# Macaron block: rotary attention between two quantised half-step feed-forward passes

A Trainium2 kernel in raw Bass, and a series of changes to it. Each change is traced through the code, then its result is given.

The kernel pipelines NB sequences through four stages: A is the first feed-forward and the attention layernorm, B the projections with rotary and high/low splits, C the softmax attention, and D the output projection with the second feed-forward. One step `s` runs A on sequence `s + 2`, B on `s + 1`, C on `s` and D on `s - 1`; the first and last steps are unrolled in Python and the middle ones form a rolled `Fori`. SP moves data, GpSimd does the `pow`, rotary and residual work, ScalarE empties PSUM and takes exponentials, VectorE does statistics and quantisation, and TensorE does matmuls and transposes. All buffers are fixed SBUF and PSUM tensors, and semaphores alone order the engines: `k_pool`, `k_dve`, `k_act` and `k_pe` count the setup, and per-stage semaphores are compared with `cnt`, `prev` and `rounds`. Row `HD` of each `BK[h]` holds ones that add the negated row maximum, kept in row `HD` of `BQ[h]`, to the scores.

## The inputs

The reference program's inputs, by name, type and shape:

~~~text
L0_attn_x: float32 [8, 512, 128]
L0_attn_Wq: float32 [128, 128]
L0_attn_bq: float32 [128]
L0_attn_Wk: float32 [128, 128]
L0_attn_bk: float32 [128]
L0_attn_Wv: float32 [128, 128]
L0_attn_bv: float32 [128]
L0_attn_Wo: float32 [128, 128]
L0_attn_bo: float32 [128]
L0_attn_nrope_freq: float32 [1]
L0_ffn_rhs: float32 [128, 128]
~~~

## The kernel

This version passes the check below.

~~~python
import concourse.bass as bass
from concourse import mybir
from contextlib import ExitStack
import math
F32 = mybir.dt.float32
F32R = mybir.dt.float32r
BF16 = mybir.dt.bfloat16
ALU = mybir.AluOpType
ACT = mybir.ActivationFunctionType
AX = mybir.AxisListType
BASE_FREQUENCY = 10000.0
MIN_L = 1.0 - 17 / 100.0
SDT_L = (BASE_FREQUENCY - MIN_L * BASE_FREQUENCY) * 2.0
INT8_MAX = 127.0
LN_EPS = 1e-5
ROUND = 1.5 * 2.0 ** 23
PI_BELOW = 3.1415925
def macaron_block(nc, x_d, wq_d, bq_d, wk_d, bk_d, wv_d, bv_d, wo_d, bo_d, freq_d, rhs_d, out_d):
    NB, T, E = x_d.shape
    P = 128
    NT = T // P
    HD = 64
    H = E // HD
    HALF = HD // 4
    SCALE = 1.0 / math.sqrt(HD)
    VW = 96
    assert E == P and T == 512 and H == 2
    x_v = x_d.rearrange("b (p t) e -> b p (t e)", p=P)
    out_v = out_d.rearrange("b (p t) e -> b p (t e)", p=P)
    ctx = ExitStack()
    with ctx:
        def sb(name, shape, dt=F32):
            return ctx.enter_context(nc.sbuf_tensor(name, shape, dt))
        def pb(name):
            return ctx.enter_context(nc.psum_tensor(name, [P, 512], F32))
        def sem(name):
            return ctx.enter_context(nc.semaphore(name))
        ident = sb("ident", [P, P])
        ident_r = sb("ident_r", [P, P], F32R)
        ident_b = sb("ident_b", [P, P], BF16)
        ones = sb("ones", [P, P])
        round_c = sb("round_c", [P, 1])
        w_qkv = sb("w_qkv", [P, 3, E])
        w_o = sb("w_o", [P, E])
        b_qk = sb("b_qk", [P, 2, E])
        bv_col = sb("bv_col", [P, 1])
        bv_mat = sb("bv_mat", [P, P])
        bo_row = sb("bo_row", [P, E])
        c_out = sb("c_out", [P, E])
        rhs_sb = sb("rhs_sb", [P, E])
        rhs_t = sb("rhs_t", [P, E])
        rhs_q0 = sb("rhs_q0", [P, E])
        rhs_qt = sb("rhs_qt", [P, E], BF16)
        rhs_q = sb("rhs_q", [P, E], BF16)
        rhs_diag = sb("rhs_diag", [P, E])
        rhs_scale = sb("rhs_scale", [P, E])
        rstat = sb("rstat", [P, 4])
        freq = sb("freq", [P, 1])
        base = sb("base", [P, 4])
        expo = sb("expo", [P, HALF])
        inv_freq = sb("inv_freq", [P, HALF])
        pos = sb("pos", [P, NT, HALF])
        angle = sb("angle", [P, NT, HALF])
        half_angle = sb("half_angle", [P, 2, NT, HALF])
        sines = sb("sines", [P, 2, NT, HALF])
        trig = sb("trig", [P, 2, NT, HALF])
        cos2 = sb("cos2", [P, NT, H, 2, HALF])
        sin2 = sb("sin2", [P, NT, H, 2, HALF])
        half_pow = sb("half_pow", [P, 2 * NT])
        X = sb("X", [P, NB * NT, E])
        f_stats = sb("f_stats", [P, 2 * NT, 6])
        f_mv = sb("f_mv", [P, 2 * NT, 2])
        f_var = sb("f_var", [P, 2 * NT])
        f_rstd = sb("f_rstd", [P, 2 * NT])
        f_xn = sb("f_xn", [P, 2 * NT, E])
        f_amax = sb("f_amax", [P, 2 * NT])
        f_scale = sb("f_scale", [P, 2 * NT])
        f_half = sb("f_half", [P, 2 * NT])
        f_inv = sb("f_inv", [P, 2 * NT])
        f_xs = sb("f_xs", [P, 2 * NT, E])
        f_q = sb("f_q", [P, 2 * NT, E], BF16)
        f_qt = sb("f_qt", [P, 2 * NT, P], BF16)
        f_y = sb("f_y", [P, 2 * NT, E])
        out_sb = sb("out_sb", [P, NT * E])
        a_stats = sb("a_stats", [P, NT, 6])
        a_mv = sb("a_mv", [P, NT, 2])
        a_var = sb("a_var", [P, NT])
        a_rstd = sb("a_rstd", [P, NT])
        a_shift = sb("a_shift", [P, NT])
        a_xn = sb("a_xn", [P, NT, E])
        xnT = sb("xnT", [P, T])
        qk = sb("qk", [P, 2, NT, E])
        rope_c = sb("rope_c", [P, 2, NT * H, 2 * HALF])
        rope_s = sb("rope_s", [P, 2, NT * H, 2, HALF])
        q_hi = sb("q_hi", [P, NT, H, 2, HD], F32R)
        q_lo = sb("q_lo", [P, H, NT, HD + 1], F32R)
        k_hl = sb("k_hl", [P, NT, H, 2, HD], F32R)
        AQ = [sb(f"AQ{h}", [P, T], F32R) for h in range(H)]
        AK = [sb(f"AK{h}", [P, T], F32R) for h in range(H)]
        BQ = [sb(f"BQ{h}", [HD + 1, T], F32R) for h in range(H)]
        BK = [sb(f"BK{h}", [HD + 1, T], F32R) for h in range(H)]
        V = sb("V", [P, NT, H, VW])
        PT = [sb(f"PT{h}", [P, NT, T]) for h in range(H)]
        rsum = sb("rsum", [P, H, NT])
        o_tok = sb("o_tok", [P, NT, H, HD])
        oT = sb("oT", [P, T])
        SM = [pb("SM0"), pb("SM1")]
        ST = [pb("ST0"), pb("ST1")]
        OB = pb("OB")
        M0, M1, M2 = pb("M0"), pb("M1"), pb("M2")
        ld_w = sem("ld_w"); ld_w2 = sem("ld_w2"); ld_w3 = sem("ld_w3")
        x_loaded = sem("x_loaded")
        k_pool = sem("k_pool")
        k_dve = sem("k_dve")
        k_act = sem("k_act")
        k_pe = sem("k_pe")
        f_stats_ok = sem("f_stats_ok"); f_mv_ok = sem("f_mv_ok"); f_var_ok = sem("f_var_ok")
        f_rstd_ok = sem("f_rstd_ok"); f_xn_ok = sem("f_xn_ok"); f_amax_ok = sem("f_amax_ok")
        f_scale_ok = sem("f_scale_ok"); f_half_ok = sem("f_half_ok"); f_inv_ok = sem("f_inv_ok"); f_xs_ok = sem("f_xs_ok")
        f_q_ok = sem("f_q_ok"); f_qtp = sem("f_qtp"); f_qt_ok = sem("f_qt_ok")
        f_mm_a = sem("f_mm_a"); f_mm_d = sem("f_mm_d")
        f_y_a = sem("f_y_a"); f_y_d = sem("f_y_d")
        x1_ok = sem("x1_ok"); a_stats_ok = sem("a_stats_ok"); a_mv_ok = sem("a_mv_ok"); a_var_ok = sem("a_var_ok")
        a_rstd_ok = sem("a_rstd_ok"); a_shift_ok = sem("a_shift_ok"); a_xn_ok = sem("a_xn_ok")
        a_xnTp = sem("a_xnTp"); xnT_ok = sem("xnT_ok")
        x1c_ok = sem("x1c_ok"); q_ps = sem("q_ps"); k_ps = sem("k_ps"); v_ps = sem("v_ps")
        q_ok = sem("q_ok"); k_ok = sem("k_ok"); v_ok = sem("v_ok")
        rope_m = [sem("rope_mq"), sem("rope_mk")]; rope_ok = [sem("rope_q"), sem("rope_k")]
        qhi_ok = sem("qhi_ok"); qlo_ok = sem("qlo_ok"); khi_ok = sem("khi_ok"); klo_ok = sem("klo_ok")
        aq_ps = [sem(f"aq_ps{h}") for h in range(H)]; ak_ps = [sem(f"ak_ps{h}") for h in range(H)]
        aq_ok = [sem(f"aq_ok{h}") for h in range(H)]; ak_ok = [sem(f"ak_ok{h}") for h in range(H)]
        bk_ok = [sem(f"bk_ok{h}") for h in range(H)]
        sm_ps = [sem(f"sm_ps{h}") for h in range(H)]; max_ok = [sem(f"max_ok{h}") for h in range(H)]
        bq_ps = [sem(f"bq_ps{h}") for h in range(H)]; bq_ok = [sem(f"bq_ok{h}") for h in range(H)]
        st_ps = [sem(f"st_ps{h}") for h in range(H)]; exp_ok = [sem(f"exp_ok{h}") for h in range(H)]
        pv_ps = [sem(f"pv_ps{h}") for h in range(H)]
        rsum_ok = [sem(f"rsum_ok{h}") for h in range(H)]; o_ok = [sem(f"o_ok{h}") for h in range(H)]
        oT_ps = sem("oT_ps"); oT_ok = sem("oT_ok"); y_ps = sem("y_ps"); x2_ok = sem("x2_ok")
        res_ok = sem("res_ok"); stored = sem("stored")
        block = ctx.enter_context(nc.Block())
        FIRST, LAST = -2, NB
        LOOP = (2, NB - 2)
        CONST_C, CONST_TRIG = 20, 18
        def runs(stage, s):
            if not isinstance(s, int):
                return True
            return 0 <= s + {"A": 2, "B": 1, "C": 0, "D": -1}[stage] < NB
        def steps(eng, step):
            for s in range(FIRST, LOOP[0]):
                step(s)
            with eng.Fori(*LOOP) as s:
                step(s)
            for s in range(LOOP[1], LAST + 1):
                step(s)
        def cnt(stage, s, n=1):
            done = s + {"A": 3, "B": 2, "C": 1, "D": 0}[stage]
            if isinstance(s, int):
                done = min(max(done, 0), NB)
            return done * n
        def prev(stage, s, n=1):
            return cnt(stage, s - 1, n)
        def rounds(s):
            return s - FIRST + 1
        def after(eng, *users):
            for ran, which, value in users:
                if ran:
                    if not isinstance(value, int) or value > 0:
                        eng.wait_ge(which, value)
                    return
        def apart(eng):
            eng.wait_ge(k_pool, 2)
        def slots(s):
            return (0 if runs("A", s) else NT), (2 * NT if runs("D", s) else NT)
        def tile_of(b, t):
            return X[:, bass.ds(b * NT + t, 1), :]
        def seq(b):
            return X[:, bass.ds(b * NT, NT), :]
        @block.sync
        def _(sp):
            sp.dma_start(freq[:, :], freq_d.rearrange("(a n) -> a n", a=1).broadcast_to([P, 1])).then_inc(ld_w, 16)
            sp.dma_start(rhs_sb[:, :], rhs_d).then_inc(ld_w2, 16)
            sp.dma_start(seq(0).rearrange("p t e -> p (t e)"), x_v[0]).then_inc(x_loaded, 16)
            for i, w in enumerate((wq_d, wk_d, wv_d)):
                sp.dma_start(w_qkv[:, i, :], w).then_inc(ld_w3, 16)
            for i, bias in enumerate((bq_d, bk_d)):
                sp.dma_start(b_qk[:, i, :], bias.rearrange("(a n) -> a n", a=1).broadcast_to([P, E])).then_inc(ld_w3, 16)
            sp.dma_start(w_o[:, :], wo_d).then_inc(ld_w3, 16)
            sp.dma_start(bv_col[:, :], bv_d.rearrange("(n a) -> n a", a=1)).then_inc(ld_w3, 16)
            sp.dma_start(bo_row[:, :], bo_d.rearrange("(a n) -> a n", a=1).broadcast_to([P, E])).then_inc(ld_w3, 16)
            for b in range(1, NB):
                sp.wait_ge(x_loaded, 16 * b)
                sp.dma_start(seq(b).rearrange("p t e -> p (t e)"), x_v[b]).then_inc(x_loaded, 16)
            def step(s):
                if runs("B", s):
                    for h in range(H):
                        sp.wait_ge(ak_ok[h], cnt("B", s))
                        sp.wait_ge(st_ps[h], cnt("C", s, NT))
                        sp.dma_start(BK[h][0:HD, :].bitcast(F32), AK[h][0:HD, :].bitcast(F32)).then_inc(bk_ok[h], 16)
                if runs("D", s):
                    sp.wait_ge(res_ok, cnt("D", s))
                    dst = out_v[bass.ds(s - 1, 1)].rearrange("b p n -> (b p) n")
                    sp.dma_start(dst, out_sb[:, :]).then_inc(stored, 16)
            steps(sp, step)
            sp.wait_ge(stored, 16 * NB)
        @block.gpsimd
        def _(pool):
            g = nc.gpsimd
            g.memset(ident[:, :], 0.0).then_inc(k_pool, 1)
            pool.wait_ge(k_pool, 1)
            g.affine_select(out=ident[:, :], in_=ident[:, :], compare_op=ALU.not_equal, fill=1.0,
                            base=0, pattern=[[-1, P]], channel_multiplier=1).then_inc(k_pool, 1)
            g.iota(pos[:, :, :], pattern=[[1, NT], [0, HALF]], base=0, channel_multiplier=NT,
                   allow_small_or_imprecise_dtypes=True).then_inc(k_pool, 1)
            g.iota(expo[:, :], pattern=[[-1, HALF]], base=0, channel_multiplier=0,
                   allow_small_or_imprecise_dtypes=True).then_inc(k_pool, 1)
            g.memset(half_pow[:, :], -0.5).then_inc(k_pool, 1)
            g.memset(q_lo[:, :, :, :].bitcast(F32), 0.0).then_inc(k_pool, 1)
            g.memset(V[:, :, :, HD:VW], 1.0).then_inc(k_pool, 1)
            def layernorm_rstd(rstd, var, n0, n1, var_ok, rstd_ok, count):
                pool.wait_ge(var_ok, count)
                g.tensor_tensor(rstd[:, n0:n1], var[:, n0:n1], half_pow[:, n0:n1], ALU.pow).then_inc(rstd_ok, 1)
            def inverse_frequencies():
                pool.wait_ge(k_dve, 6)
                g.tensor_tensor(inv_freq[:, :], base[:, 3:4].broadcast_to([P, HALF]), expo[:, :], ALU.pow).then_inc(k_pool, 1)
            def step(s):
                lo, hi = slots(s)
                if s == FIRST if isinstance(s, int) else False:
                    inverse_frequencies()
                if runs("D", s) or runs("A", s):
                    layernorm_rstd(f_rstd, f_var, lo, hi, f_var_ok, f_rstd_ok, rounds(s))
                if runs("B", s):
                    pool.wait_ge(a_xn_ok, cnt("B", s))
                    if isinstance(s, int) and s == -1:
                        pool.wait_ge(k_dve, CONST_C)
                    g.tensor_tensor(seq(s + 1), seq(s + 1), c_out[:, :].unsqueeze(1).broadcast_to([P, NT, E]),
                                    ALU.add).then_inc(x1c_ok, 1)
                    for i, (ready, m_ok, r_ok) in enumerate(((q_ok, rope_m[0], rope_ok[0]), (k_ok, rope_m[1], rope_ok[1]))):
                        v = qk[:, i, :, :].rearrange("p t (h s c) -> p (t h) s c", h=H, s=2)[:, :, 1, :]
                        v2 = v.rearrange("p n (s c) -> p n s c", s=2)
                        sin_v = sin2[:, :, :, :, :].rearrange("p t h s c -> p (t h) s c")
                        pool.wait_ge(ready, cnt("B", s))
                        if isinstance(s, int) and s == -1 and i == 0:
                            pool.wait_ge(k_dve, CONST_TRIG)
                        g.tensor_tensor(rope_c[:, i], v, cos2[:, :, :, :, :].rearrange("p t h s c -> p (t h) (s c)"), ALU.mult).then_inc(m_ok, 1)
                        for j in range(2):
                            g.tensor_tensor(rope_s[:, i, :, j, :], v2[:, :, 1 - j, :], sin_v[:, :, j, :], ALU.mult).then_inc(m_ok, 1)
                        pool.wait_ge(m_ok, cnt("B", s, 3))
                        g.tensor_tensor(v, rope_c[:, i], rope_s[:, i].rearrange("p n s c -> p n (s c)"), ALU.add).then_inc(r_ok, 1)
                    q_v = qk[:, 0, :, :].rearrange("p t (h d) -> p t h d", h=H)
                    k_v = qk[:, 1, :, :].rearrange("p t (h d) -> p t h d", h=H)
                    apart(pool)
                    pool.wait_ge(rope_ok[0], cnt("B", s))
                    after(pool, (True, aq_ps[1], prev("B", s)))
                    g.tensor_scalar(q_hi[:, :, :, :, :].rearrange("p t h s d -> p (t h) s d"),
                                    qk[:, 0, :, :].rearrange("p t (h d) -> p (t h) d", h=H).unsqueeze(2).broadcast_to([P, NT * H, 2, HD]),
                                    1.0, 0.0, ALU.mult, ALU.add).then_inc(qhi_ok, 1)
                    apart(pool)
                    pool.wait_ge(rope_ok[1], cnt("B", s))
                    after(pool, (True, ak_ps[1], prev("B", s)))
                    g.tensor_scalar(k_hl[:, :, :, 0, :], k_v, 1.0, 0.0, ALU.mult, ALU.add).then_inc(khi_ok, 1)
                    pool.wait_ge(qhi_ok, cnt("B", s))
                    if isinstance(s, int) and s == -1:
                        pool.wait_ge(k_pool, 6)
                    after(pool, (True, bq_ps[1], cnt("C", s)))
                    g.tensor_tensor(q_lo[:, :, :, 0:HD].rearrange("p h t d -> p t h d"), q_v,
                                    q_hi[:, :, :, 0, :].bitcast(F32), ALU.subtract).then_inc(qlo_ok, 1)
                    pool.wait_ge(khi_ok, cnt("B", s))
                    g.tensor_tensor(k_hl[:, :, :, 1, :], k_v, k_hl[:, :, :, 0, :].bitcast(F32), ALU.subtract).then_inc(klo_ok, 1)
                if runs("A", s):
                    pool.wait_ge(f_y_a, cnt("A", s))
                    g.tensor_tensor(seq(s + 2), f_y[:, 0:NT, :], seq(s + 2), ALU.add).then_inc(x1_ok, 1)
                if runs("D", s):
                    pool.wait_ge(f_y_d, cnt("D", s))
                    after(pool, (True, stored, prev("D", s, 16)))
                    g.tensor_tensor(out_sb[:, :].rearrange("p (t e) -> p t e", t=NT), f_y[:, NT:2 * NT, :], seq(s - 1),
                                    ALU.add).then_inc(res_ok, 1)
                if runs("A", s):
                    layernorm_rstd(a_rstd, a_var, 0, NT, a_var_ok, a_rstd_ok, cnt("A", s))
            steps(pool, step)
        @block.scalar
        def _(act):
            a = nc.scalar
            act.wait_ge(ld_w, 16)
            a.activation(base[:, 0:1], freq[:, :], ACT.Exp, scale=-1.0).then_inc(k_act, 1)
            act.wait_ge(k_dve, 8)
            a.activation(sines[:, :, :, :], half_angle[:, :, :, :], ACT.Sin).then_inc(k_act, 1)
            def step(s):
                if runs("D", s):
                    act.wait_ge(oT_ps, cnt("D", s))
                    after(act, (True, y_ps, prev("D", s)))
                    a.activation(oT[:, :], M0[:, :], ACT.Copy).then_inc(oT_ok, 1)
                for h in range(H):
                    if runs("C", s):
                        act.wait_ge(bq_ps[h], cnt("C", s))
                        after(act, (True, st_ps[h], prev("C", s, NT)))
                        a.activation(BQ[h][:, :], M1[0:HD + 1, :], ACT.Copy).then_inc(bq_ok[h], 1)
                        for kt in range(NT):
                            act.wait_ge(st_ps[h], prev("C", s, NT) + kt + 1)
                            if kt == 0:
                                after(act, (True, pv_ps[h], prev("C", s)))
                            a.activation(PT[h][:, kt, :], ST[kt % 2][:, :], ACT.Exp, scale=SCALE).then_inc(exp_ok[h], 1)
                lo, hi = slots(s)
                act.wait_ge(f_qtp, rounds(s))
                a.activation(f_qt[:, lo:hi, :], M1[:, :].bitcast(BF16)[:, lo * P:hi * P].rearrange("p (t n) -> p t n", n=P),
                             ACT.Copy).then_inc(f_qt_ok, 1)
                if runs("B", s):
                    act.wait_ge(v_ps, cnt("B", s))
                    a.activation(V[:, :, :, 0:HD], M1[:, :].rearrange("p (t h d) -> p t h d", t=NT, h=H), ACT.Copy).then_inc(v_ok, 1)
                    for h in range(H):
                        act.wait_ge(aq_ps[h], cnt("B", s))
                        a.activation(AQ[h][:, :], (SM[0], M0)[h][:, :], ACT.Copy).then_inc(aq_ok[h], 1)
                        act.wait_ge(ak_ps[h], cnt("B", s))
                        after(act, (True, bk_ok[h], prev("B", s, 16)))
                        a.activation(AK[h][:, :], (SM[1], M2)[h][:, :], ACT.Copy).then_inc(ak_ok[h], 1)
                if runs("A", s):
                    act.wait_ge(a_shift_ok, cnt("A", s))
                    after(act, (True, a_xnTp, prev("A", s)))
                    for t in range(NT):
                        last = a.activation(a_xn[:, t:t + 1, :], tile_of(s + 2, t), ACT.Identity, bias=a_shift[:, t:t + 1], scale=a_rstd[:, t:t + 1])
                    last.then_inc(a_xn_ok, 1)
                    act.wait_ge(a_xnTp, cnt("A", s))
                    after(act, (True, v_ps, cnt("B", s)))
                    a.activation(xnT[:, :], M1[:, :], ACT.Copy).then_inc(xnT_ok, 1)
            steps(act, step)
        @block.vector
        def _(dve):
            v = nc.vector
            n = [0]
            def const(ins):
                n[0] += 1
                ins.then_inc(k_dve, 1)
                dve.wait_ge(k_dve, n[0])
            dve.wait_ge(k_pool, 2)
            const(v.tensor_copy(ident_r[:, :], ident[:, :]))
            const(v.tensor_copy(ident_b[:, :], ident[:, :]))
            for h in range(H):
                v.memset(BK[h][HD:HD + 1, :].bitcast(F32), 1.0)
            const(v.memset(ones[:, :], 1.0))
            dve.wait_ge(k_act, 1)
            dve.wait_ge(k_pool, 4)
            const(v.tensor_scalar(base[:, 1:2], base[:, 0:1], 1.0, None, ALU.add))
            v.tensor_scalar(expo[:, :], expo[:, :], 1.0 / HALF, None, ALU.mult)
            const(v.reciprocal(base[:, 2:3], base[:, 1:2]))
            const(v.tensor_scalar(base[:, 3:4], base[:, 2:3], SDT_L, MIN_L * BASE_FREQUENCY, ALU.mult, ALU.add))
            def rotary_angles():
                dve.wait_ge(k_pool, 8)
                const(v.tensor_tensor(angle[:, :, :], pos[:, :, :], inv_freq[:, :].unsqueeze(1).broadcast_to([P, NT, HALF]), ALU.mult))
                v.tensor_scalar(half_angle[:, 0], angle[:, :, :], math.pi / (T - 1), PI_BELOW, ALU.mult, ALU.min)
                const(v.tensor_scalar(half_angle[:, 1], angle[:, :, :], -math.pi / (T - 1), math.pi / 2, ALU.mult, ALU.add))
            def ffn_weight():
                dve.wait_ge(k_pe, 1)
                const(v.tensor_copy(rhs_t[:, :], M0[:, 0:E]))
                const(v.tensor_reduce(rstat[:, 0:1], rhs_t[:, :], AX.X, ALU.max, apply_absolute_value=True))
                const(v.tensor_scalar(rstat[:, 1:2], rstat[:, 0:1], 1e-12, 1.0 / INT8_MAX, ALU.max, ALU.mult))
                const(v.reciprocal(rstat[:, 2:3], rstat[:, 1:2]))
                v.tensor_scalar(rhs_diag[:, :], ident[:, :], rstat[:, 1:2], None, ALU.mult)
                const(v.tensor_scalar(rhs_q0[:, :], rhs_t[:, :], rstat[:, 2:3], None, ALU.mult))
                const(v.tensor_scalar(rhs_qt[:, :], rhs_q0[:, :], ROUND, -ROUND, ALU.add, ALU.add))
                dve.wait_ge(k_pe, 2)
                const(v.tensor_copy(rhs_q[:, :], M1[:, 0:E // 2].bitcast(BF16)))
                dve.wait_ge(k_pe, 3)
                const(v.tensor_copy(rhs_scale[:, :], M2[:, 0:E]))
            def rotary_tables():
                dve.wait_ge(k_act, 2)
                v.tensor_tensor(trig[:, 0], sines[:, 0], sines[:, 0], ALU.mult)
                const(v.tensor_tensor(trig[:, 1], sines[:, 0], sines[:, 1], ALU.mult))
                for h in range(H):
                    for j in range(2):
                        v.tensor_scalar(cos2[:, :, h, j, :], trig[:, 0], -2.0, 1.0, ALU.mult, ALU.add)
                        last = v.tensor_scalar(sin2[:, :, h, j, :], trig[:, 1], (-2.0, 2.0)[j], None, ALU.mult)
                const(last)
            def output_constant():
                dve.wait_ge(ld_w3, 16 * 8)
                const(v.tensor_scalar(bv_mat[:, :], ones[:, :], bv_col[:, 0:1], None, ALU.mult))
                dve.wait_ge(k_pe, 4)
                const(v.tensor_tensor(c_out[:, :], M0[:, 0:E], bo_row[:, :], ALU.add))
            rotary_angles()
            ffn_weight()
            def row_max(s, h):
                for qt in range(NT):
                    dve.wait_ge(sm_ps[h], prev("C", s, NT) + qt + 1)
                    v.tensor_reduce(q_lo[:, h, qt, HD:HD + 1], SM[qt % 2][:, :], AX.X, ALU.max, negate=True).then_inc(max_ok[h], 1)
            def normalise(s, h):
                ob = OB[:, 0:NT * VW].rearrange("p (t c) -> p t c", c=VW)
                dve.wait_ge(pv_ps[h], cnt("C", s))
                v.reciprocal(rsum[:, h, :], ob[:, :, HD]).then_inc(rsum_ok[h], 1)
                dve.wait_ge(rsum_ok[h], cnt("C", s))
                after(dve, (True, oT_ps, prev("C", s)))
                v.tensor_tensor(o_tok[:, :, h, :], ob[:, :, 0:HD], rsum[:, h, :].unsqueeze(2).broadcast_to([P, NT, HD]),
                                ALU.mult).then_inc(o_ok[h], 1)
            def step(s):
                lo, hi = slots(s)
                halves = [(0, s + 2)] * runs("A", s) + [(NT, s - 1)] * runs("D", s)
                if runs("C", s):
                    for h in range(H):
                        row_max(s, h)
                if runs("D", s):
                    dve.wait_ge(y_ps, cnt("D", s))
                    dve.wait_ge(x1c_ok, cnt("D", s))
                    v.tensor_tensor(seq(s - 1), M2[:, :].rearrange("p (t e) -> p t e", t=NT), seq(s - 1), ALU.add).then_inc(x2_ok, 1)
                apart(dve)
                if runs("A", s):
                    dve.wait_ge(x_loaded, cnt("A", s, 16))
                if runs("D", s):
                    dve.wait_ge(x2_ok, cnt("D", s))
                for o, b in halves:
                    for t in range(NT):
                        last = v.bn_stats(f_stats[:, o + t, :], tile_of(b, t))
                last.then_inc(f_stats_ok, 1)
                apart(dve)
                dve.wait_ge(f_stats_ok, rounds(s))
                for t in range(lo, hi):
                    last = v.bn_aggr(f_mv[:, t, :], f_stats[:, t, :])
                last.then_inc(f_mv_ok, 1)
                dve.wait_ge(f_mv_ok, rounds(s))
                v.tensor_scalar(f_var[:, lo:hi], f_mv[:, lo:hi, 1], LN_EPS, None, ALU.add).then_inc(f_var_ok, 1)
                if runs("B", s):
                    for i, (ps, bank, ok) in enumerate(((q_ps, M0, q_ok), (k_ps, M2, k_ok))):
                        dve.wait_ge(ps, cnt("B", s))
                        after(dve, (True, (qlo_ok, klo_ok)[i], prev("B", s)))
                        if isinstance(s, int) and s == -1:
                            dve.wait_ge(ld_w3, 16 * 8)
                        v.tensor_tensor(qk[:, i, :, :], bank[:, :].rearrange("p (t e) -> p t e", t=NT),
                                        b_qk[:, i, :].unsqueeze(1).broadcast_to([P, NT, E]), ALU.add).then_inc(ok, 1)
                dve.wait_ge(f_rstd_ok, rounds(s))
                for o, b in halves:
                    for t in range(NT):
                        last = v.tensor_scalar(f_xn[:, o + t:o + t + 1, :], tile_of(b, t), f_mv[:, o + t, 0:1], f_rstd[:, o + t:o + t + 1],
                                               ALU.subtract, ALU.mult)
                last.then_inc(f_xn_ok, 1)
                dve.wait_ge(f_xn_ok, rounds(s))
                v.tensor_reduce(f_amax[:, lo:hi], f_xn[:, lo:hi, :], AX.X, ALU.max, apply_absolute_value=True).then_inc(f_amax_ok, 1)
                dve.wait_ge(f_amax_ok, rounds(s))
                v.tensor_scalar(f_scale[:, lo:hi], f_amax[:, lo:hi], 1e-12, 1.0 / INT8_MAX, ALU.max, ALU.mult).then_inc(f_scale_ok, 1)
                dve.wait_ge(f_scale_ok, rounds(s))
                v.tensor_scalar(f_half[:, lo:hi], f_scale[:, lo:hi], 0.5, None, ALU.mult).then_inc(f_half_ok, 1)
                v.reciprocal(f_inv[:, lo:hi], f_scale[:, lo:hi]).then_inc(f_inv_ok, 1)
                dve.wait_ge(f_inv_ok, rounds(s))
                v.tensor_tensor(f_xs[:, lo:hi, :], f_xn[:, lo:hi, :], f_inv[:, lo:hi].unsqueeze(2).broadcast_to([P, hi - lo, E]),
                                ALU.mult).then_inc(f_xs_ok, 1)
                dve.wait_ge(f_xs_ok, rounds(s))
                after(dve, (True, f_qtp, rounds(s) - 1))
                v.tensor_scalar(f_q[:, lo:hi, :], f_xs[:, lo:hi, :], ROUND, -ROUND, ALU.add, ALU.add).then_inc(f_q_ok, 1)
                if runs("C", s):
                    normalise(s, 0)
                for o, stage, mm, bank, ok in ((0, "A", f_mm_a, M0, f_y_a), (NT, "D", f_mm_d, M2, f_y_d)):
                    if runs(stage, s):
                        dve.wait_ge(mm, cnt(stage, s))
                        after(dve, (True, (x1_ok, res_ok)[o > 0], prev(stage, s)))
                        for t in range(NT):
                            last = v.scalar_tensor_tensor(f_y[:, o + t, :], bank[:, t * E:(t + 1) * E], f_half[:, o + t:o + t + 1],
                                                          rhs_scale[:, :], ALU.mult, ALU.mult)
                        last.then_inc(ok, 1)
                if runs("A", s):
                    apart(dve)
                    dve.wait_ge(x1_ok, cnt("A", s))
                    for t in range(NT):
                        last = v.bn_stats(a_stats[:, t, :], tile_of(s + 2, t))
                    last.then_inc(a_stats_ok, 1)
                    apart(dve)
                    dve.wait_ge(a_stats_ok, cnt("A", s))
                    for t in range(NT):
                        last = v.bn_aggr(a_mv[:, t, :], a_stats[:, t, :])
                    last.then_inc(a_mv_ok, 1)
                    dve.wait_ge(a_mv_ok, cnt("A", s))
                    v.tensor_scalar(a_var[:, :], a_mv[:, :, 1], LN_EPS, None, ALU.add).then_inc(a_var_ok, 1)
                if runs("C", s):
                    normalise(s, 1)
                if runs("A", s):
                    dve.wait_ge(a_rstd_ok, cnt("A", s))
                    after(dve, (True, a_xn_ok, prev("A", s)))
                    v.scalar_tensor_tensor(a_shift[:, :], a_mv[:, :, 0], -1.0, a_rstd[:, :], ALU.mult, ALU.mult).then_inc(a_shift_ok, 1)
                if isinstance(s, int) and s == FIRST:
                    rotary_tables()
                    output_constant()
            steps(dve, step)
        @block.tensor
        def _(pe):
            t_ = nc.tensor
            pe.wait_ge(k_pool, 2)
            pe.wait_ge(ld_w2, 16)
            t_.transpose(M0[:, 0:E], rhs_sb[:, :], ident[:, :]).then_inc(k_pe, 1)
            pe.wait_ge(k_dve, 14)
            t_.transpose(M1[:, 0:E // 2].bitcast(BF16), rhs_qt[:, :], ident_b[:, :]).then_inc(k_pe, 1)
            t_.matmul(M2[:, 0:E], ones[:, :], rhs_diag[:, :], start=True, stop=True).then_inc(k_pe, 1)
            def output_constant():
                pe.wait_ge(k_dve, 19)
                pe.wait_ge(ld_w3, 16 * 8)
                t_.matmul(M0[:, 0:E], bv_mat[:, :], w_o[:, :], start=True, stop=True).then_inc(k_pe, 1)
            def scores_for_max(s, h):
                pe.wait_ge(aq_ok[h], cnt("C", s))
                pe.wait_ge(ak_ok[h], cnt("C", s))
                for qt in range(NT):
                    if qt >= 2:
                        pe.wait_ge(max_ok[h], prev("C", s, NT) + qt - 1)
                    elif h:
                        pe.wait_ge(max_ok[0], prev("C", s, NT) + qt + 3)
                    t_.matmul(SM[qt % 2][:, :], AQ[h][:, qt * P:(qt + 1) * P], AK[h][:, :], start=True, stop=True).then_inc(sm_ps[h], 1)
            def q_low(s, h):
                pe.wait_ge(max_ok[h], cnt("C", s, NT))
                if h == 0:
                    after(pe, (runs("A", s - 1), xnT_ok, prev("A", s)), (runs("B", s - 1), v_ok, prev("B", s)), (True, f_qt_ok, rounds(s) - 1))
                else:
                    pe.wait_ge(bq_ok[0], cnt("C", s))
                for qt in range(NT):
                    last = t_.transpose(M1[0:HD + 1, qt * P:(qt + 1) * P].bitcast(F32R), q_lo[:, h, qt, :], ident_r[:, :])
                last.then_inc(bq_ps[h], 1)
            def scores(s, h):
                pe.wait_ge(bq_ok[h], cnt("C", s))
                pe.wait_ge(bk_ok[h], cnt("C", s, 16))
                if isinstance(s, int) and s == 0:
                    pe.wait_ge(k_pool, 7)
                    pe.wait_ge(k_dve, 3)
                for kt in range(NT):
                    if kt >= 2:
                        pe.wait_ge(exp_ok[h], prev("C", s, NT) + kt - 1)
                    elif h:
                        pe.wait_ge(exp_ok[0], prev("C", s, NT) + kt + 3)
                    else:
                        after(pe, (True, exp_ok[1], prev("C", s, NT)))
                    t_.matmul(ST[kt % 2][:, :], AK[h][:, kt * P:(kt + 1) * P], AQ[h][:, :], start=True, stop=False)
                    t_.matmul(ST[kt % 2][:, :], BK[h][:, kt * P:(kt + 1) * P], BQ[h][:, :], start=False, stop=True).then_inc(st_ps[h], 1)
            def values(s, h, tiles):
                for qt in tiles:
                    if qt == 0:
                        pe.wait_ge(exp_ok[h], cnt("C", s, NT))
                        pe.wait_ge(v_ok, cnt("C", s))
                        after(pe, (True, o_ok[1 - h], cnt("C", s) if h else prev("C", s)))
                    for kt in range(NT):
                        last = t_.matmul(OB[:, qt * VW:(qt + 1) * VW], PT[h][:, kt, qt * P:(qt + 1) * P], V[:, kt, h, :],
                                         start=(kt == 0), stop=(kt == NT - 1))
                if tiles[-1] == NT - 1:
                    last.then_inc(pv_ps[h], 1)
            def project(s, i, bank, ok):
                for t in range(NT):
                    last = t_.matmul(bank[:, t * E:(t + 1) * E], xnT[:, t * P:(t + 1) * P], w_qkv[:, i, :], start=True, stop=True)
                last.then_inc(ok, 1)
            def step(s):
                first = isinstance(s, int) and s == FIRST
                lo, hi = slots(s)
                if runs("C", s):
                    scores_for_max(s, 0)
                if runs("D", s):
                    pe.wait_ge(o_ok[1], cnt("D", s))
                    after(pe, (runs("B", s - 1), aq_ok[1], prev("B", s)), (runs("A", s - 1), f_y_a, prev("A", s)), (True, oT_ok, prev("D", s)))
                    for t in range(NT):
                        last = t_.transpose(M0[:, t * P:(t + 1) * P], o_tok[:, t, :, :].rearrange("p h d -> p (h d)"), ident[:, :])
                    last.then_inc(oT_ps, 1)
                if runs("C", s):
                    scores_for_max(s, 1)
                    q_low(s, 0)
                if runs("D", s):
                    pe.wait_ge(oT_ok, cnt("D", s))
                    after(pe, (runs("B", s - 1), ak_ok[1], prev("B", s)), (True, f_y_d, prev("D", s)))
                    for t in range(NT):
                        last = t_.matmul(M2[:, t * E:(t + 1) * E], oT[:, t * P:(t + 1) * P], w_o[:, :], start=True, stop=True)
                    last.then_inc(y_ps, 1)
                if runs("C", s):
                    scores(s, 0)
                    q_low(s, 1)
                if runs("B", s):
                    pe.wait_ge(xnT_ok, cnt("B", s))
                    if isinstance(s, int) and s == -1:
                        pe.wait_ge(ld_w3, 16 * 8)
                        pe.wait_ge(k_dve, CONST_C)
                    after(pe, (runs("D", s), oT_ok, cnt("D", s)), (runs("B", s - 1), aq_ok[1], prev("B", s)), (True, f_y_a, prev("A", s)))
                    project(s, 0, M0, q_ps)
                    after(pe, (runs("D", s), x2_ok, cnt("D", s)), (runs("B", s - 1), ak_ok[1], prev("B", s)))
                    project(s, 1, M2, k_ps)
                if runs("C", s):
                    values(s, 0, range(NT))
                    scores(s, 1)
                if first:
                    pe.wait_ge(k_dve, 16)
                pe.wait_ge(f_q_ok, rounds(s))
                after(pe, (runs("C", s), bq_ok[1], cnt("C", s)), (runs("A", s - 1), xnT_ok, prev("A", s)), (True, f_qt_ok, rounds(s) - 1))
                for t in range(lo, hi):
                    last = t_.transpose(M1[:, :].bitcast(BF16)[:, t * P:(t + 1) * P], f_q[:, t, :], ident_b[:, :])
                last.then_inc(f_qtp, 1)
                if runs("C", s):
                    values(s, 1, range(NT // 2))
                pe.wait_ge(f_qt_ok, rounds(s))
                if runs("A", s):
                    after(pe, (runs("B", s), q_ok, cnt("B", s)))
                    for t in range(NT):
                        last = t_.matmul(M0[:, t * E:(t + 1) * E], f_qt[:, t, :], rhs_q[:, :], start=True, stop=True)
                    last.then_inc(f_mm_a, 1)
                if runs("D", s):
                    after(pe, (runs("B", s), k_ok, cnt("B", s)), (True, x2_ok, cnt("D", s)))
                    for t in range(NT):
                        last = t_.matmul(M2[:, t * E:(t + 1) * E], f_qt[:, NT + t, :], rhs_q[:, :], start=True, stop=True)
                    last.then_inc(f_mm_d, 1)
                if runs("C", s):
                    values(s, 1, range(NT // 2, NT))
                if runs("B", s):
                    pe.wait_ge(f_qt_ok, rounds(s))
                    project(s, 2, M1, v_ps)
                    pe.wait_ge(qhi_ok, cnt("B", s))
                    after(pe, (runs("C", s), max_ok[1], cnt("C", s, NT)))
                    for t in range(NT):
                        last = t_.transpose(SM[0][:, t * P:(t + 1) * P].bitcast(F32R),
                                            q_hi[:, t, 0, :, :].rearrange("p s d -> p (s d)"), ident_r[:, :])
                    last.then_inc(aq_ps[0], 1)
                    pe.wait_ge(klo_ok, cnt("B", s))
                    for t in range(NT):
                        last = t_.transpose(SM[1][:, t * P:(t + 1) * P].bitcast(F32R),
                                            k_hl[:, t, 0, :, :].rearrange("p s d -> p (s d)"), ident_r[:, :])
                    last.then_inc(ak_ps[0], 1)
                    after(pe, (runs("A", s), f_y_a, cnt("A", s)), (True, q_ok, cnt("B", s)))
                    for t in range(NT):
                        last = t_.transpose(M0[:, t * P:(t + 1) * P].bitcast(F32R),
                                            q_hi[:, t, 1, :, :].rearrange("p s d -> p (s d)"), ident_r[:, :])
                    last.then_inc(aq_ps[1], 1)
                    after(pe, (runs("D", s), f_y_d, cnt("D", s)), (True, k_ok, cnt("B", s)))
                    for t in range(NT):
                        last = t_.transpose(M2[:, t * P:(t + 1) * P].bitcast(F32R),
                                            k_hl[:, t, 1, :, :].rearrange("p s d -> p (s d)"), ident_r[:, :])
                    last.then_inc(ak_ps[1], 1)
                if first:
                    pe.wait_ge(f_y_a, 1)
                    output_constant()
                if runs("A", s):
                    pe.wait_ge(a_xn_ok, cnt("A", s))
                    after(pe, (runs("B", s), v_ok, cnt("B", s)), (True, f_qt_ok, rounds(s)))
                    for t in range(NT):
                        last = t_.transpose(M1[:, t * P:(t + 1) * P], a_xn[:, t, :], ident[:, :])
                    last.then_inc(a_xnTp, 1)
            steps(pe, step)
_INS = ["L0_attn_x", "L0_attn_Wq", "L0_attn_bq", "L0_attn_Wk", "L0_attn_bk", "L0_attn_Wv", "L0_attn_bv",
        "L0_attn_Wo", "L0_attn_bo", "L0_attn_nrope_freq", "L0_ffn_rhs"]
def kernel(**inputs):
    import numpy as _np
    import concourse.bacc as _bacc
    from concourse import mybir as _mybir
    from concourse.bass_utils import run_bass_kernel_spmd as _run
    nc = _bacc.Bacc("TRN2", target_bir_lowering=False, num_devices=1)
    arrays, args = {}, []
    for name in _INS:
        a = _np.ascontiguousarray(inputs[name])
        arrays[f"in_{name}"] = a
        args.append(nc.dram_tensor(f"in_{name}", a.shape, _mybir.dt.from_np(a.dtype), kind="ExternalInput").ap())
    shape = inputs["L0_attn_x"].shape
    out = nc.dram_tensor("out", shape, _mybir.dt.float32, kind="ExternalOutput").ap()
    macaron_block(nc, *args, out)
    return _run(nc, [arrays], core_ids=[0]).results[0]["out"]
~~~

## The check

Each version is built for the chip and then run in the instruction-level simulator with its race detector on. The run must end, and the outputs must be finite and agree with the reference within bounds. A version can fail by a data race (a PSUM bank conflict among them), a semaphore race, a deadlock, NaN or inf, wrong values, a read of memory that it has not written, or a refusal by the build. The simulator fills memory that was never written with NaN and refuses most reads of bytes that still belong to an earlier tile.

## Change 1, to the kernel above

~~~diff
--- before.py
+++ after.py
@@ -139,7 +139,7 @@
         res_ok = sem("res_ok"); stored = sem("stored")
         block = ctx.enter_context(nc.Block())
         FIRST, LAST = -2, NB
-        LOOP = (2, NB - 2)
+        LOOP = (1, NB - 2)
         CONST_C, CONST_TRIG = 20, 18
         def runs(stage, s):
             if not isinstance(s, int):
@@ -254,7 +254,6 @@
                     g.tensor_scalar(q_hi[:, :, :, :, :].rearrange("p t h s d -> p (t h) s d"),
                                     qk[:, 0, :, :].rearrange("p t (h d) -> p (t h) d", h=H).unsqueeze(2).broadcast_to([P, NT * H, 2, HD]),
                                     1.0, 0.0, ALU.mult, ALU.add).then_inc(qhi_ok, 1)
-                    apart(pool)
                     pool.wait_ge(rope_ok[1], cnt("B", s))
                     after(pool, (True, ak_ps[1], prev("B", s)))
                     g.tensor_scalar(k_hl[:, :, :, 0, :], k_v, 1.0, 0.0, ALU.mult, ALU.add).then_inc(khi_ok, 1)
@@ -333,8 +332,6 @@
             dve.wait_ge(k_pool, 2)
             const(v.tensor_copy(ident_r[:, :], ident[:, :]))
             const(v.tensor_copy(ident_b[:, :], ident[:, :]))
-            for h in range(H):
-                v.memset(BK[h][HD:HD + 1, :].bitcast(F32), 1.0)
             const(v.memset(ones[:, :], 1.0))
             dve.wait_ge(k_act, 1)
             dve.wait_ge(k_pool, 4)
~~~

The change starts the rolled loop one step earlier, at 1, removes the `apart(pool)` call ahead of the `k_hl` write, and removes the Vector memset of row `HD` of each `BK[h]`. Two things are to be checked: whether the remaining waits on `rope_ok[1]` and `ak_ps[1]` order the `k_hl` write, and whether `BK[h][HD:HD + 1, :]` is written before `scores` reads it.

The `k_hl` write takes `k_v` from slot 1 of `qk`, whose last writer is the rotary add that increments `rope_ok[1]`; `pool.wait_ge(rope_ok[1], cnt("B", s))` covers it. The previous step's last readers of `k_hl` are TensorE transposes, and `ak_ps[1]` is incremented by the last of them, so the wait at `prev("B", s)` covers the overwrite. The removed call asked for `k_pool` at 2, which the `apart(pool)` ahead of `q_hi` in the same step already asks. This place holds.

`BK[h]` has `HD + 1` rows, 0 to 64. With the memset gone, its writer is the DMA into `BK[h][0:HD, :]`, which fills rows 0 to 63.

At `s` equal to 0, `scores(s, 0)` waits for `bq_ok[0]`, `bk_ok[0]` at 16, `k_pool` at 7 and `k_dve` at 3. All are reached, since the `ones` memset still makes the third `k_dve` increment. The second matmul then takes `BK[h][:, kt * P:(kt + 1) * P]`, all 65 rows, against `BQ[h]`. Row 64 was never written, so the matmul reads unwritten memory.

Verdict: it reads memory that it has not written, or goes out of bounds.

Result: the version read memory that it had not written, or went out of bounds.

~~~text
RuntimeError: Attempt to read data for sbuf tensor BK0 (id: 72) accessed memory that's partially uninitialized
~~~

## Change 2, to the kernel above

~~~diff
--- before.py
+++ after.py
@@ -139,7 +139,7 @@
         res_ok = sem("res_ok"); stored = sem("stored")
         block = ctx.enter_context(nc.Block())
         FIRST, LAST = -2, NB
-        LOOP = (2, NB - 2)
+        LOOP = (1, NB - 2)
         CONST_C, CONST_TRIG = 20, 18
         def runs(stage, s):
             if not isinstance(s, int):
@@ -343,7 +343,7 @@
             const(v.reciprocal(base[:, 2:3], base[:, 1:2]))
             const(v.tensor_scalar(base[:, 3:4], base[:, 2:3], SDT_L, MIN_L * BASE_FREQUENCY, ALU.mult, ALU.add))
             def rotary_angles():
-                dve.wait_ge(k_pool, 8)
+                dve.wait_ge(k_pool, 10)
                 const(v.tensor_tensor(angle[:, :, :], pos[:, :, :], inv_freq[:, :].unsqueeze(1).broadcast_to([P, NT, HALF]), ALU.mult))
                 v.tensor_scalar(half_angle[:, 0], angle[:, :, :], math.pi / (T - 1), PI_BELOW, ALU.mult, ALU.min)
                 const(v.tensor_scalar(half_angle[:, 1], angle[:, :, :], -math.pi / (T - 1), math.pi / 2, ALU.mult, ALU.add))
@@ -398,7 +398,6 @@
                     dve.wait_ge(y_ps, cnt("D", s))
                     dve.wait_ge(x1c_ok, cnt("D", s))
                     v.tensor_tensor(seq(s - 1), M2[:, :].rearrange("p (t e) -> p t e", t=NT), seq(s - 1), ALU.add).then_inc(x2_ok, 1)
-                apart(dve)
                 if runs("A", s):
                     dve.wait_ge(x_loaded, cnt("A", s, 16))
                 if runs("D", s):
~~~

The change starts the rolled loop one step earlier, at 1, raises the `k_pool` wait in `rotary_angles` from 8 to 10, and removes the `apart(dve)` call ahead of the `f_stats` work. Two things are to be checked: whether the waits on `x_loaded` and `x2_ok` order every `X` read by that `bn_stats`, and whether the increments of `k_pool` reach 10.

The removed `apart(dve)` asks for `k_pool` at 2, which the Vector queue already waited for ahead of `ident_r`. The `bn_stats` reads sequences `s + 2` and `s - 1`. The first comes from a DMA: `cnt("A", s, 16)` is 16(s + 3), and each load issues only after the earlier ones have added their 16. The second is last written by the add that increments `x2_ok`, waited for at `cnt("D", s)`. Every `X` read is ordered.

`k_pool` is incremented by `ident`, `affine_select`, `pos`, `expo`, `half_pow`, `q_lo`, `V` and, at `FIRST` only, `inv_freq`: eight times. `dve.wait_ge(k_pool, 10)` asks for two more than exist.

VectorE stops there with `k_dve` at 6. GpSimd passes `pool.wait_ge(k_dve, 6)`, makes the eighth increment and then needs `f_var_ok` at 1 from VectorE's first step. ScalarE needs `k_dve` at 8 before `sines`, TensorE needs 14 before its second transpose, and SP needs `ak_ok[0]` from ScalarE. Each of these engines waits on VectorE's progress, and VectorE waits on GpSimd's count, so the circle is closed.

Verdict: it deadlocks.

Result: the version deadlocked.

~~~text
DeadlockException: Deadlock detected!
simulate(): machine quiescent with 30 timeline(s) still parked — deadlock:
  core 0 I-1235: parked on DeviceAcquire { device: Engine { engine: PE, component: WAIT_STAGE }, role: OTHER, parts: DeviceParts { mask: 65535, mode: 0 } }
  core 0 I-1235: parked on SemWait { wait: SyncWait { sync_type: semaphore, id: 105, ant_name: Some("k_dve"), wait_mode: sem_ge_imm, wait_value: Some(14), wait_reg: None }, receive_overhead_ns: 29 }
  core 0 I-1236: parked on DeviceAcquire { device: Engine { engine: PE, component: WAIT_STAGE }, role: OTHER, parts: DeviceParts { mask: 65535, mode: 0 } }
  core 0 I-1238: parked on DeviceAcquire { device: Engine { engine: PE, component: WAIT_STAGE }, role: OTHER, parts: DeviceParts { mask: 65535, mode: 0 } }
[cut]
~~~

## Change 3, to the kernel above

~~~diff
--- before.py
+++ after.py
@@ -139,7 +139,7 @@
         res_ok = sem("res_ok"); stored = sem("stored")
         block = ctx.enter_context(nc.Block())
         FIRST, LAST = -2, NB
-        LOOP = (2, NB - 2)
+        LOOP = (1, NB - 2)
         CONST_C, CONST_TRIG = 20, 18
         def runs(stage, s):
             if not isinstance(s, int):
@@ -599,7 +599,7 @@
                     after(pe, (runs("C", s), max_ok[1], cnt("C", s, NT)))
                     for t in range(NT):
                         last = t_.transpose(SM[0][:, t * P:(t + 1) * P].bitcast(F32R),
-                                            q_hi[:, t, 0, :, :].rearrange("p s d -> p (s d)"), ident_r[:, :])
+                                            q_hi[:, t, 0, 0:1, :].broadcast_to([P, 2, HD]), ident_r[:, :])
                     last.then_inc(aq_ps[0], 1)
                     pe.wait_ge(klo_ok, cnt("B", s))
                     for t in range(NT):
@@ -609,7 +609,7 @@
                     after(pe, (runs("A", s), f_y_a, cnt("A", s)), (True, q_ok, cnt("B", s)))
                     for t in range(NT):
                         last = t_.transpose(M0[:, t * P:(t + 1) * P].bitcast(F32R),
-                                            q_hi[:, t, 1, :, :].rearrange("p s d -> p (s d)"), ident_r[:, :])
+                                            q_hi[:, t, 1, 0:1, :].broadcast_to([P, 2, HD]), ident_r[:, :])
                     last.then_inc(aq_ps[1], 1)
                     after(pe, (runs("D", s), f_y_d, cnt("D", s)), (True, k_ok, cnt("B", s)))
                     for t in range(NT):
~~~

The change starts the rolled loop one step earlier, at 1, and makes the `q_hi` transposes read slot 0 twice through a broadcast instead of reading slots 0 and 1. Two things are to be checked: whether the broadcast `[P, 2, HD]` operand gives the transposes the same 128 columns as the two slots, and whether the waits of every stage hold for a rolled step at `s` equal to 1.

`q_hi` is `[P, NT, H, 2, HD]`, and its `tensor_scalar` reads `qk` through `.unsqueeze(2).broadcast_to([P, NT * H, 2, HD])`, so slots 0 and 1 hold equal values. Reading slot 0 twice names the same 128 values per partition. The shape differs, though. Two real slots lie 64 elements apart and merge into one run of 128; the broadcast has a step of 0 over 2, then a step of 1 over 64. Merging needs an outer step of 64, so two free dimensions remain.

The Trainium skill's TensorE page gives a transpose as `in.T @ identity` and a matmul as `lhsT.T @ rhs`. The `q_hi` operand is therefore the stationary one, which must be a [K, M] pattern: partitions and exactly one free dimension. This operand has two.

At `s` equal to 1 all four stages run, with counts 4, 3, 2 and 1, as the rolled form assumes. TensorE's part of the build never gets that far: stage B is first traced at `s` equal to -1, and the transpose into `SM[0]` is refused there.

Verdict: the build refuses it.

Result: the version was refused by the build.

~~~text
AssertionError: matmul: the stationary operand (lhsT) lowers to [[1024, 128], [0, 2], [1, 64]], which must be a [K, M] pattern with exactly one free dimension (got 3 dims including the partition dim); slice or rearrange lhsT so its free dims merge (the compiler back end: "RHS AP can only have one free dimension")
  line 477, in macaron_block: @block.tensor
  line 628, in _: steps(pe, step)
  line 150, in steps: step(s)
  line 601, in step: last = t_.transpose(SM[0][:, t * P:(t + 1) * P].bitcast(F32R),
~~~

## Change 4, to the kernel above

~~~diff
--- before.py
+++ after.py
@@ -139,7 +139,7 @@
         res_ok = sem("res_ok"); stored = sem("stored")
         block = ctx.enter_context(nc.Block())
         FIRST, LAST = -2, NB
-        LOOP = (2, NB - 2)
+        LOOP = (1, NB - 2)
         CONST_C, CONST_TRIG = 20, 18
         def runs(stage, s):
             if not isinstance(s, int):
@@ -407,7 +407,6 @@
                     for t in range(NT):
                         last = v.bn_stats(f_stats[:, o + t, :], tile_of(b, t))
                 last.then_inc(f_stats_ok, 1)
-                apart(dve)
                 dve.wait_ge(f_stats_ok, rounds(s))
                 for t in range(lo, hi):
                     last = v.bn_aggr(f_mv[:, t, :], f_stats[:, t, :])
@@ -452,7 +451,6 @@
                                                           rhs_scale[:, :], ALU.mult, ALU.mult)
                         last.then_inc(ok, 1)
                 if runs("A", s):
-                    apart(dve)
                     dve.wait_ge(x1_ok, cnt("A", s))
                     for t in range(NT):
                         last = v.bn_stats(a_stats[:, t, :], tile_of(s + 2, t))
~~~

The change starts the rolled loop one step earlier, at 1, and removes the `apart(dve)` calls ahead of the `f_stats_ok` wait and the `x1_ok` wait. Two things are to be checked: whether the waits on `f_stats_ok` and `x1_ok` by themselves order the `f_stats` and `X` reads that follow them, and whether the counts from `cnt` and `prev` are right for a rolled step at `s` equal to 1.

Each removed `apart(dve)` waits for `k_pool` at 2, a value the Vector queue already waited for ahead of `ident_r`, and `k_pool` only rises. `f_stats` is written by `bn_stats`, whose last instruction increments `f_stats_ok`. The Trainium skill's PSUM page calls VectorE's queue strict FIFO, so that increment stands behind the earlier tiles, and `bn_aggr` follows the wait at `rounds(s)`. Sequence `s + 2` of `X` is rewritten by GpSimd's add, which increments `x1_ok`; the wait at `cnt("A", s)` precedes the second `bn_stats`. Both reads are ordered.

At `s` equal to 1 every stage runs: A on 3, B on 2, C on 1, D on 0. `rounds` gives 4, matching one `f_stats_ok` increment in each of steps -2, -1, 0 and 1. `cnt` gives 4, 3, 2 and 1, and `prev` gives 3, 2, 1 and 0, and the clamp, skipped in the rolled form, would change none of them. The zeros reach `y_ps`, `res_ok` and `stored` as waits for at least 0, which pass at once. The choices on `runs("A", s - 1)` and `runs("B", s - 1)` are true for step 0, as the rolled form assumes. The conditions on `s` equal to `FIRST`, -1 and 0 stay in unrolled steps.

Verdict: it passes the check.

Result: the version passed the check.
